# A change to a kernel

A Trainium2 kernel in raw Bass. Each change is traced through the code before it is run; then its result is given, and at the end why.

## The inputs

From the reference program:

~~~python
kernel_name = 'mk_gnn_ffn_d1_gnn_r8_162dd4'
~~~

The reference program's inputs, by name, type and shape:

~~~text
x: float32 [1250, 768]
src: int32 [21250]
dst: int32 [21250]
L0_gnn_W1: float32 [768, 2048]
L0_gnn_att_src1: float32 [4, 512]
L0_gnn_att_dst1: float32 [4, 512]
L0_gnn_b1: float32 [2048]
L0_gnn_W2: float32 [2048, 768]
L0_gnn_att_src2: float32 [1, 768]
L0_gnn_att_dst2: float32 [1, 768]
L0_gnn_b2: float32 [768]
L0_ffn_Wr: float32 [768, 8]
L0_ffn_w1: float32 [8, 768, 384]
L0_ffn_w3: float32 [8, 768, 384]
L0_ffn_w2: float32 [8, 384, 768]
L0_ffn_s1: float32 [768, 384]
L0_ffn_s3: float32 [768, 384]
L0_ffn_s2: float32 [384, 768]
~~~

## The kernel

This version passes the check below. Parts that the changes do not touch are left out, as marked.

~~~python
from contextlib import ExitStack
import numpy as np
import concourse.bass as bass
from concourse import mybir
ALU = mybir.AluOpType
ACT = mybir.ActivationFunctionType
AX = mybir.AxisListType
F32 = mybir.dt.float32
F16 = mybir.dt.float16
BF16 = mybir.dt.bfloat16
I32 = mybir.dt.int32
U32 = mybir.dt.uint32
# ... lines 13 to 18 left out
def build(nc, x, src, dst, W1, as1, ad1, b1, W2, as2, ad2, b2, Wr, w1, w3, w2, s1, s3, s2, out):
    N, D = x.shape
    NE = src.shape[0]
    H, C = as1.shape
    E, _, INNER = w1.shape
    T = 125
    NT = N // T
    KD = D // 128
    CH = C // 128
    NCH = H * CH
# ... lines 29 to 42 left out
    NB = len(DB)
    NG = NB * (CH + 1)
# ... lines 45 to 103 left out
    H1O = [at(o + 8000 * b, [128, 2, 4, CH, T], F16) for b in range(2)]; o += 16000
# ... lines 105 to 115 left out
    HT = [at(o, [128, 2, NCH, T], F16) for o in (o_t, o_h1, o_h1 + 8000, o_y)]
# ... lines 117 to 165 left out
    b1c = small([128, NCH], F32)
    V2F = small([128, NCH, 2], F32)
    V2S = small([128, NCH, 2, 2], F16)
# ... lines 169 to 218 left out
    H1D = dram("h1_d", [NT, 128, 2, NCH, T], F16)
# ... lines 220 to 222 left out
    with ctx:
# ... lines 224 to 318 left out
        s_x2h = sem("x2T_hi")
        s_x2lo = sem("x2T_lo")
        s_wrl = sem("router_loaded")
        s_lg = sem("logits_done")
        s_lgm = sem("logits_shifted")
        s_pe = sem("probs_exp")
        s_wg = [sem(f"ffn_weights_loaded{q}") for q in range(3)]
        s_wgh = sem("ffn_weights_hi")
        s_wgl = sem("ffn_weights_lo")
        s_gdn = sem("gate_done")
        s_udn = sem("up_done")
        s_sg = sem("silu_made")
        s_gx = sem("gate_times_up")
        s_ah = sem("act_hi")
        s_alo = sem("act_lo")
        s_s3 = sem("scores_split")
        s_s3t = sem("scores_transposed")
        s_s3c = sem("scores_rows_made")
        s_sd3 = sem("shared_down_done")
        s_sdc = sem("shared_copied")
        s_sdr = sem("shared_added")
        s_rr = sem("rank_rows_done")
        s_rk = sem("rank_rows_used")
        s_ind = sem("slots_onehot_made")
        s_tk = sem("token_table_done")
        s_tok = sem("token_table_made")
        s_xg = [sem(f"rows_gathered{b}") for b in range(XGN)]
        s_xgt = sem("rows_transposed")
        s_xgh = sem("rows_hi")
        s_xgl = sem("rows_lo")
        s_ed = sem("expert_down_done")
        s_yo = sem("expert_rows_made")
        s_tkf = sem("slot_numbers_made")
        s_wsl = sem("slot_weights_made")
        s_ysc = [sem(f"expert_rows_added_to_out{b}") for b in range(4)]
        s_fin = sem("x2_and_shared_stored")
        block = ctx.enter_context(nc.Block())
        def w1_use(h, k):
            return KD * (h - 1) + k
        def w1_in(h, k):
            if h == 0:
                return W1F[:, k, :], s_wst[0], 16
            u = w1_use(h, k)
            return WST[:, u % 2, 0:C], s_wst[u % 2], 16 * (u // 2 + 1 + (1 - u % 2))
        def step(h, b, i):
            return NT * (NB * h + b) + i
        def ht_use(j):
            return (HT[0], s_ht[0], 16) if j == 0 else (HT[1 + (j - 1) % 3], s_ht[1 + (j - 1) % 3], 16 * (1 + (j - 1) // 3))
        def max_row(h):
            return ROWM[:, :] if 0 < h < H else ROW[:, 0, :]
        def bank2(j):
            return (0, 2, 6)[j % 3]
# ... lines 371 to 385 stand in the diff
                return range(g - 8, g - 7) if g >= 8 else range(0)
            if h == H - 1:
                return range(min(7 + g, NCH), min(8 + g, NCH))
            return range(0)
        HALF = 2304
        ROWS = (slice(0, 112), slice(112, T))
        def ffn_weights(n):
            if n == 0:
                return s1, s3, s2
            return w1[n - 1], w3[n - 1], w2[n - 1]
        @block.sync
        def _(sp):
            sp.dma_start(ED[:, 0], src.rearrange("(a q p) -> q a p", a=2, p=T)).then_inc(s_edges, 16)
            sp.dma_start(ED[:, 1], dst.rearrange("(a q p) -> q a p", a=2, p=T)).then_inc(s_edges, 16)
            for n, (a, b) in enumerate(PIECES):
                for r in ROWS:
                    sp.dma_start(XA[r, a:b, :], x[T * a:T * b, :].rearrange("(i p) d -> p i d", p=T)[r]
                                 ).then_inc(s_x[n], 16)
            sp.dma_start(W1F[:, :, :], W1[:, 0:C].rearrange("(k p) c -> p k c", p=128)).then_inc(s_wst[0], 16)
            with nc.allow_non_contiguous_dma(reason="one small column load"):
                sp.dma_start(b1c[:, :], b1.rearrange("(c p) -> p c", p=128)).then_inc(s_bias, 16)
            def load_w(u, view):
                sp.wait_ge(s_wl, KD + max(u - 1, 0))
                sp.dma_start(WST[:, u % 2, :], view).then_inc(s_wst[u % 2], 16)
            def load_w1(h):
                load_al(h)
                load_w1_rows(h, range(KD))
            def load_al(h):
                if h:
                    sp.wait_ge(s_hl, NT * h)
                for r in ROWS:
                    n = r.stop - r.start
                    sp.dma_start(AR1[r, 0, :], as1[h:h + 1, :].to_broadcast([n, C])).then_inc(s_arep, 16)
                    sp.dma_start(AR1[r, 1, :], ad1[h:h + 1, :].to_broadcast([n, C])).then_inc(s_arep, 16)
            def load_w1_rows(h, ks):
                for k in ks:
                    load_w(w1_use(h, k), W1[128 * k:128 * k + 128, C * h:C * h + C])
            def store_xt(i):
                sp.wait_ge(s_xtl, i + 1)
                sp.dma_start(XTD[i], XTR[:, i % 3].rearrange("p a k n -> p (a k n)")).then_inc(s_xts[i % 3], 16)
            def slot_uses(v):
                return 16 * (v // 3 + 1)
            def load_xt(h, i):
                v = NT + NT * h + i
                if v - 3 < NT:
                    sp.wait_ge(s_xts[v % 3], slot_uses(v - 3))
                else:
                    sp.wait_ge(s_proj, v - 3 - NT + 1)
                if h == 0:
                    sp.wait_ge(s_xts[i % 3], slot_uses(i))
                sp.dma_start(XTR[:, v % 3].rearrange("p a k n -> p (a k n)"), XTD[i]).then_inc(s_xts[v % 3], 16)
            def load_v2(ch):
                if ch >= 3:
                    sp.wait_ge(s_vp, 2 * (ch - 2))
                sp.dma_start(WV[ch % 3][:, :], W2[128 * ch:128 * ch + 128, :]).then_inc(s_w2g[ch % 3], 16)
            load_al(0)
            sp.dma_start(A2R[:, 0, :], as2.to_broadcast([128, D])).then_inc(s_a2v, 16)
# ... lines 443 to 450 left out
            for ch in range(3 + NT, NCH):
# ... lines 452 to 465 left out
            def load_masks(h, t):
                u = (NT // 2) * (h - 1) + t
                if u < 2:
                    sp.wait_ge(s_mu, NT)
                else:
                    sp.wait_ge(s_mu, NT * (1 + (u - 2) // (NT // 2)) + 2 * ((u - 2) % (NT // 2)) + 2)
                for r in ROWS:
                    sp.dma_start(MSKL[u % 2][r, :, :],
                                 MSKD[2 * t:2 * t + 2].rearrange("j p n -> p j n")[r]).then_inc(s_ml[u % 2], 16)
            def chain_shift(h):
                sp.wait_ge(s_aac, h + 1)
                sp.dma_start(AAD[h], TR[:, :]).then_inc(s_aad, 16)
                sp.wait_ge(s_aad, 16 * (h + 1))
                if h:
                    sp.wait_ge(s_p1, NT * NB * h)
                    sp.wait_ge(s_p2, NT * NB * h)
                for r in ROWS:
                    sp.dma_start(ROW[r, :, :].rearrange("p a n -> p (a n)"),
                                 AAD[h:h + 1].rearrange("o a n -> o (a n)").to_broadcast([r.stop - r.start, 2 * N])
                                 ).then_inc(s_rows, 16)
            def store_h1(k):
                h, b = divmod(k, NB)
                j0, nj = TB[b].start, len(TB[b])
                sp.wait_ge(s_y6, CH * (k + 1))
                for part in range(2):
                    sp.dma_start(H1D[j0:j0 + nj, :, part, CH * h:CH * h + CH, :].rearrange("j p c n -> p j (c n)"),
                                 H1O[k % 2][:, part, 0:nj, :, :].rearrange("p j c n -> p j (c n)")
                                 ).then_inc(s_h1s[k % 2], 16)
            load_w1(1)
            sp.wait_ge(s_vp, 2 * NCH)
            chain_row(0)
            for i in range(3):
                load_xt(1, i)
            for j in range(NT):
                sp.wait_ge(s_mm, j + 1)
                for r in ROWS:
                    sp.dma_start(MSKD[j, r], MSK[r, j % 2, :]).then_inc(s_ms[j % 2], 16)
            for i in range(3, 6):
                load_xt(1, i)
            chain_shift(0)
            for i in range(6, NT):
                load_xt(1, i)
            for b in range(2):
                sp.wait_ge(s_ms[b], 32 * (NT // 2))
            def load_w2(ch):
                if ch == 0:
                    sp.wait_ge(s_mu, NT * H)
                if ch >= 3:
                    sp.wait_ge(s_w2l, ch - 2)
                u = NCH + ch
                sp.dma_start(W2G[u % 3][:, :], W2[128 * ch:128 * ch + 128, :]).then_inc(s_w2g[u % 3], 16)
            for h in range(H):
                if h + 1 < H:
                    if h:
                        store_h1(NB * h - 1)
                        for i in range(3, NT):
                            load_xt(h + 1, i)
# ... lines 523 to 528 stand in the diff
                        load_al(h + 2)
                        load_w1_rows(h + 2, range(2))
                    load_masks(h + 1, 3)
                    load_masks(h + 1, 4)
                    if h + 2 < H:
                        load_w1_rows(h + 2, range(2, KD))
                    chain_shift(h + 1)
                    if h + 2 < H:
                        for t in range(2):
                            load_masks(h + 2, t)
                    else:
# ... lines 540 to 546 stand in the diff
                    else:
                        for ch in range(3, 7):
                            load_w2(ch)
                    store_h1(NB * h + 1)
                else:
                    for ch in range(7, 10):
                        load_w2(ch)
                    store_h1(NB * h - 1)
                    for ch in range(10, 14):
                        load_w2(ch)
                    store_h1(NB * h)
                    for ch in range(14, NCH):
                        load_w2(ch)
            def load_ht(j):
                place, arrived, value = ht_use(j)
                if j == 0:
                    sp.wait_ge(s_h1s[(NB * H - 3) % 2], 32 * ((NB * H - 3) // 2 + 1))
                    sp.wait_ge(s_h1s[(NB * H - 4) % 2], 32 * ((NB * H - 4) // 2 + 1))
                    sp.wait_ge(s_p6, NT * NB * H)
                elif j == 1:
                    sp.wait_ge(s_a2, NB * H - 1)
                    sp.wait_ge(s_h1s[(NB * H - 2) % 2], 32 * ((NB * H - 2) // 2 + 1))
                elif j == 2:
                    sp.wait_ge(s_a2, NB * H)
                    sp.wait_ge(s_h1s[(NB * H - 1) % 2], 32 * ((NB * H - 1) // 2 + 1))
                elif j >= 4:
                    sp.wait_ge(s_pj2, j - 2)
                sp.dma_start(place[:, :, :, :].rearrange("p a c n -> p (a c n)"),
                             H1D[j].rearrange("p a c n -> p (a c n)")).then_inc(arrived, 16)
            load_ht(0)
            store_h1(NB * H - 2)
            load_ht(1)
            sp.wait_ge(s_w2l, NCH)
            for t in range(2):
                load_masks(H, t)
            store_h1(NB * H - 1)
            chain_row(H)
            load_ht(2)
            load_ht(3)
            for t in range(2, 5):
                load_masks(H, t)
            load_ht(4)
            chain_shift(H)
            for j in range(5, NT):
                load_ht(j)
            sp.wait_ge(s_pj2, NT)
            for r in ROWS:
                sp.dma_start(B2R[r, :], b2.rearrange("(o d) -> o d", o=1).to_broadcast([r.stop - r.start, D])
                             ).then_inc(s_bias, 16)
            for j in range(NT):
                for r in ROWS:
                    sp.dma_start(X2[r, j, :], x[T * j:T * j + T, :][r]).then_inc(s_xr[j], 16)
            sp.wait_ge(s_p4, NT * NB * (H + 1))
            def weight_part(n, q):
                w = ffn_weights(n)[q]
                place = WG0 if n == 0 and q < 2 else WG
                sp.dma_start(place[:, HALF * q:HALF * q + HALF].rearrange("p (k i) -> p k i", i=w.shape[1]),
                             w.rearrange("(k p) i -> p k i", p=128)).then_inc(s_wg[q], 16)
            weight_part(0, 0)
            weight_part(0, 1)
            def store_xn(i):
                sp.wait_ge(s_xn2, i + 1)
                for r in ROWS:
                    sp.dma_start(XND[T * i:T * i + T, :][r], XN2[r, i % 2, :]).then_inc(s_xns[i % 2], 16)
            for i in range(NT - 1):
                store_xn(i)
            sp.wait_ge(s_at2, NT)
# ... lines 614 to 631 left out
        def _(pool):
# ... lines 633 to 656 left out
            for ch in range(NCH):
# ... lines 658 to 739 left out
        def _(act):
# ... lines 741 to 751 left out
            def h_hi(h, i):
                act.wait_ge(s_proj, NT * h + i + 1)
                if h >= 2 and i == 0:
                    act.wait_ge(s_att, NG * (h - 1))
                A(HB[h % 2][:, i, 0, :], PS[0:T, 6 + i % 2, :], ACT.Copy, scale=1.0 / SW).then_inc(s_hh, 1)
# ... lines 757 to 770 left out
            for i in range(NT):
                h_hi(0, i)
                while k * NT < 2 * NCH * (i + 1):
# ... lines 774 to 797 left out
            def p_hi(h, b, i):
# ... lines 799 to 803 left out
                elif h:
                    act.wait_ge(s_att, NG * (h - 1) + (CH + 1) * (b + 1))
                if q == 0:
                    act.wait_ge(s_ctok, 1)
                A(P[:, i, 0, lo:lo + n], TMP[:, q % NTMP, 0:n], ACT.Copy).then_inc(s_p5, 1)
            p_made = [0] * (H + 1)
            def p_steps(h, n):
                for u in range(p_made[h], min(p_made[h] + n, NT * NB + 2)):
                    if u == 0:
                        p_branch(h, 0, 0)
                    if u + 1 < NT * NB:
                        p_branch(h, *divmod(u + 1, NT))
                    if u < NT * NB:
                        p_exp(h, *divmod(u, NT))
                    if 1 <= u <= NT * NB:
                        p_hi(h, *divmod(u - 1, NT))
                p_made[h] = min(p_made[h] + n, NT * NB + 2)
            def y_step(h, b, c):
                g = CH * h + c
                y = CH * (NB * h + b) + c
                n = DB[b][1]
                act.wait_ge(s_y1, y + 1)
                if y >= 1:
                    act.wait_ge(s_y3, y)
                if y == 0:
                    act.wait_ge(s_bias, 16)
                A(RB[:, 0:n], YB[:, y % 3, 0:n], ACT.Relu, bias=b1c[:, g:g + 1], scale=1.0 / SX
                  ).then_inc(s_yr, 1)
                A(YB[:, y % 3, 0:n], YB[:, y % 3, 0:n], ACT.Exp, bias=b1c[:, g:g + 1], scale=1.0 / SX
                  ).then_inc(s_y2, 1)
            def y_hi(h, b, c):
                k = NB * h + b
                y = CH * k + c
                n, nj = DB[b][1], len(TB[b])
                act.wait_ge(s_y3, y + 1)
                if c == 0 and k >= 2:
                    act.wait_ge(s_h1s[k % 2], 32 * (k // 2))
                    act.wait_ge(s_a2, k - 1)
                A(H1O[k % 2][:, 0, 0:nj, c, :], YB[:, y % 3, 0:n].rearrange("p (j n) -> p j n", n=T), ACT.Copy, scale=SX
                  ).then_inc(s_y5, 1)
            def w2_hi(ch):
                if ch == 9:
                    act.wait_ge(s_att, NG * (H - 1))
                u = NCH + ch
                act.wait_ge(s_w2g[u % 3], 16 * (u // 3 + 1))
                A(W2S[ch][:, 0, :], W2G[u % 3][:, :], ACT.Copy, scale=SW).then_inc(s_w2h, 1)
            for j in range(NT):
                act.wait_ge(s_mt, j + 1)
                if j >= 2:
                    act.wait_ge(s_ms[j % 2], 32 * (j // 2))
                    act.wait_ge(s_mu, j - 1)
                A(MSK[:, j % 2, :].rearrange("p (a i n) -> p a i n", a=2, n=T), blocks16(PH, T, 2 * (j % 3)),
                  ACT.Relu, bias=1.0, scale=-1.0).then_inc(s_act, 1)
                act.wait_ge(s_act, j + 1)
                A(MSK[:, j % 2, :], MSK[:, j % 2, :], ACT.Copy, scale=NEG).then_inc(s_mm, 1)
# ... lines 859 to 870 stand in the diff
                    if c >= 0:
                        y_step(h, b, c)
                    p_steps(h, cur // 2)
                    if h + 1 < H:
                        p_steps(h + 1, NEXT_STEPS[g] // 2)
                    if c >= 0:
                        y_hi(h, b, c)
                    p_steps(h, cur - cur // 2)
                    if h + 1 < H:
                        p_steps(h + 1, NEXT_STEPS[g] - NEXT_STEPS[g] // 2)
                    if h + 2 < H and g in W1_AT:
# ... lines 882 to 887 stand in the diff
                b = bank2(j)
                A(H2[j][:, 0, 0:D].rearrange("p (a n) -> p a n", a=2), PS[0:T, b:b + 2, 0:DH], ACT.Copy,
                  scale=1.0 / SW).then_inc(s_h2h, 1)
            act.wait_ge(s_wrl, 16)
            A(WRS[:, :, 0, :], WRG[:, :, :], ACT.Copy, scale=SW).then_inc(s_wh, 1)
            for j in range(NT):
                p_steps(H, P2_STEPS[j])
                h2_hi(j)
            assert p_made[H] == NT * NB + 2
            def x2t_hi(i):
                act.wait_ge(s_x2t, i + 1)
                b = 2 * (i % 2)
                A(X2T[:, 0, :, T * i:T * i + T].rearrange("p (a k) n -> p a k n", a=2),
                  PS[:, b:b + 2, 0:375].rearrange("p a (k n) -> p a k n", n=T), ACT.Copy).then_inc(s_x2h, 1)
            for j in range(NT):
                act.wait_ge(s_var, len(PIECES) + 1 + j)
                A(SD[:, j:j + 1], MV[:, j, 1:2], ACT.Sqrt).then_inc(s_sd, 1)
                if j:
                    x2t_hi(j - 1)
            def ffn_hi(n, q):
                act.wait_ge(s_wg[q], 16 * (n + 1))
                if n == 0:
                    act.wait_ge(s_at2, NT)
                if n >= 2 and q == 0:
                    if n == 2:
                        act.wait_ge(s_sd3, NT)
                    else:
                        act.wait_ge(s_ed, 4 * (n - 2))
                A(WS[n % 2][:, 0, HALF * q:HALF * q + HALF], (WG0 if n == 0 and q < 2 else WG)[:, HALF * q:HALF * q + HALF], ACT.Copy,
                  scale=SW).then_inc(s_wgh, 1)
            ffn_hi(0, 0)
            x2t_hi(NT - 1)
            ffn_hi(0, 1)
            ffn_hi(0, 2)
            act.wait_ge(s_lgm, 1)
            A(LG[:, :, :], LG[:, :, :], ACT.Exp).then_inc(s_pe, 1)
            def silu(n, w):
                act.wait_ge(s_gdn, n + 1)
                if n >= 2:
                    act.wait_ge(s_alo, n - 1)
                A(SG[:, n % 2, 0:w], PS[:, 6, 0:w], ACT.Silu, scale=1.0 / (SX * SW)).then_inc(s_sg, 1)
            def act_hi(n, dst_, w):
                act.wait_ge(s_gx, n + 1)
                A(dst_, SG[:, n % 2, 0:w], ACT.Copy).then_inc(s_ah, 1)
            for n in range(9):
                lo, w = BLK[n % 3]
                silu(n, w)
                act_hi(n, AB[:, 0, n // 3, lo:lo + w], w)
                if 1 <= n <= 3:
                    ffn_hi(1, n - 1)
            for j in range(NT):
                act.wait_ge(s_sd3, j + 1)
# ... lines 940 to 983 left out
        def _(dve):
# ... lines 985 to 1032 left out
            def h_lo(h, i):
                q = NT * h + i
                if i == 0:
                    dve.wait_ge(s_arep, 64 * (h + 1))
                dve.wait_ge(s_hh, q + 1)
                for a in range(2):
                    V.tensor_tensor_reduce(HB[h % 2][:, i, 1, :], PS[0:T, 6 + i % 2, :], AR1[:, a, :],
                                           1.0 / (SX * SW), 0.0, ALU.mult, ALU.add, AL[:, a, h, i:i + 1]
                                           ).then_inc(s_dve, 1)
                    made[0] += 1
                    dve.wait_ge(s_dve, made[0])
                V.scalar_tensor_tensor(HB[h % 2][:, i, 1, :], PS[0:T, 6 + i % 2, :], 1.0 / SW,
                                       HB[h % 2][:, i, 0, :], ALU.mult, ALU.subtract).then_inc(s_hl, 1)
# ... lines 1046 to 1054 left out
            for i in range(NT):
# ... lines 1056 to 1059 left out
                h_lo(0, i)
# ... lines 1061 to 1102 left out
            dve.wait_ge(s_va, 2 * NCH)
# ... lines 1104 to 1151 left out
            def p_steps(h, n):
                for u in range(p_made[h], min(p_made[h] + n, NT * NB + 2)):
                    if u < NT * NB:
                        p_leaky(h, *divmod(u, NT))
                    if 1 <= u <= NT * NB:
                        p_count(h, *divmod(u - 1, NT))
                    if 2 <= u:
                        p_lo(h, *divmod(u - 2, NT))
                p_made[h] = min(p_made[h] + n, NT * NB + 2)
            for j in range(NT):
                chain_max(0, j)
                if j % 3 == 2:
                    h_lo(1, j // 3)
            chain_shift(0)
            chain_shift_rows(0)
            def den_read(h, b):
                a = NG * h + (CH + 1) * b
                n = DB[b][1]
                dve.wait_ge(s_att, a + 1)
                V.reciprocal(RDEN[:, 0:n], PS[:, a % 4, 0:n]).then_inc(s_rd, 1)
            def att_read(h, b, c):
                a = NG * h + (CH + 1) * b + c + 1
                y = CH * (NB * h + b) + c
                n = DB[b][1]
                if c == 0:
                    dve.wait_ge(s_rd, NB * h + b + 1)
                dve.wait_ge(s_att, a + 1)
                if y >= 3:
                    dve.wait_ge(s_y6, y - 2)
                V.tensor_tensor(YB[:, y % 3, 0:n], PS[:, a % 4, 0:n], RDEN[:, 0:n], ALU.mult).then_inc(s_y1, 1)
            def y_elu(h, b, c):
                y = CH * (NB * h + b) + c
                n = DB[b][1]
                dve.wait_ge(s_y2, y + 1)
                V.scalar_tensor_tensor(YB[:, y % 3, 0:n], YB[:, y % 3, 0:n], -1.0, RB[:, 0:n], ALU.add,
                                       ALU.min).then_inc(s_y3, 1)
            def h1_lo(h, b, c):
                k = NB * h + b
                y = CH * k + c
                n, nj = DB[b][1], len(TB[b])
                dve.wait_ge(s_y5, y + 1)
                V.scalar_tensor_tensor(H1O[k % 2][:, 1, 0:nj, c, :], YB[:, y % 3, 0:n].rearrange("p (j n) -> p j n", n=T),
                                       SX, H1O[k % 2][:, 0, 0:nj, c, :], ALU.mult, ALU.subtract).then_inc(s_y6, 1)
            def a2_add(k):
                j0, nj = TB[k % NB].start, len(TB[k % NB])
                dve.wait_ge(s_a2, k + 1)
                if k:
                    dve.wait_ge(s_a2r, k)
                V.tensor_tensor(A2C[:, 2 * j0:2 * j0 + 2 * nj], A2C[:, 2 * j0:2 * j0 + 2 * nj], PS[0:T, 4, 0:2 * nj], ALU.add
                                ).then_inc(s_a2r, 1)
            def w2_lo(ch):
                dve.wait_ge(s_w2h, ch + 1)
# ... lines 1204 to 1215 stand in the diff
                    cur = CUR_STEPS[h][g]
                    if c < 0:
                        den_read(h, b)
                    else:
                        att_read(h, b, c)
                    if h + 1 < H and g == ROW_AT:
                        chain_row(h + 1)
                    if h + 1 < H and g == SHIFT_AT:
                        chain_shift_rows(h + 1)
                    p_steps(h, cur // 2)
                    if h + 1 < H:
                        p_steps(h + 1, NEXT_STEPS[g] // 2)
                    if c >= 0:
                        y_elu(h, b, c)
                    if c == 1 and NB * h + b:
                        a2_add(NB * h + b - 1)
                    if h + 1 < H and MAX_STEPS[g]:
                        for j in range(maxed, maxed + MAX_STEPS[g]):
                            chain_max(h + 1, j)
                        maxed += MAX_STEPS[g]
                        if maxed == NT:
                            chain_shift(h + 1)
                    p_steps(h, cur - cur // 2)
                    if h + 1 < H:
                        p_steps(h + 1, NEXT_STEPS[g] - NEXT_STEPS[g] // 2)
                    if c >= 0:
                        h1_lo(h, b, c)
                    if h + 2 < H and g in W1_AT:
# ... lines 1244 to 1249 stand in the diff
            V.tensor_scalar(AL[:, 1, H, :], A2C[:, 1:2 * NT:2], 1.0 / (SX * SW), None, ALU.mult).then_inc(s_a2r, 1)
            dve.wait_ge(s_a2r, NB * H + 1)
            chain_row(H)
            def h2_lo(j):
                dve.wait_ge(s_h2h, j + 1)
                b = bank2(j)
                V.memset(H2[j][:, 0, D:D + 1], 1.0).then_inc(s_h2l, 1)
                V.memset(H2[j][:, 1, D:D + 1], 0.0).then_inc(s_h2l, 1)
                V.scalar_tensor_tensor(H2[j][:, 1, 0:D].rearrange("p (a n) -> p a n", a=2),
                                       PS[0:T, b:b + 2, 0:DH], 1.0 / SW,
                                       H2[j][:, 0, 0:D].rearrange("p (a n) -> p a n", a=2), ALU.mult,
                                       ALU.subtract).then_inc(s_h2l, 1)
            dve.wait_ge(s_wh, KD * H + 1)
            V.scalar_tensor_tensor(WRS[:, :, 1, :], WRG[:, :, :], SW, WRS[:, :, 0, :], ALU.mult, ALU.subtract
                                   ).then_inc(s_wl, 1)
            h2_lo(0)
            for j in range(NT):
                chain_max(H, j)
            chain_shift(H)
            h2_lo(1)
            chain_shift_rows(H)
            for j in range(2, NT):
                p_steps(H, P2_STEPS[j])
                h2_lo(j)
            def x2t_lo(i):
                dve.wait_ge(s_x2h, i + 1)
                b = 2 * (i % 2)
                V.tensor_tensor(X2T[:, 1, :, T * i:T * i + T].rearrange("p (a k) n -> p a k n", a=2),
                                PS[:, b:b + 2, 0:375].rearrange("p a (k n) -> p a k n", n=T),
                                X2T[:, 0, :, T * i:T * i + T].rearrange("p (a k) n -> p a k n", a=2),
                                ALU.subtract).then_inc(s_x2lo, 1)
            for j in range(NT):
                dve.wait_ge(s_at2, j + 1)
                b = 4 + 2 * (j % 2)
                link(V.reciprocal(ZZ[:, j:j + 1], PS[0:T, b + 1, DH - 1:DH]))
                link(V.tensor_scalar(ZZ[:, j:j + 1], ZZ[:, j:j + 1], 1.0 / SX, None, ALU.mult))
                dve.wait_ge(s_xb, j + 1)
                link(V.scalar_tensor_tensor(X2[:, j, 0:DH + 1], PS[0:T, b, 0:DH + 1], ZZ[:, j:j + 1],
                                            X2[:, j, 0:DH + 1], ALU.mult, ALU.add))
                V.scalar_tensor_tensor(X2[:, j, DH + 1:D], PS[0:T, b + 1, 0:DH - 1], ZZ[:, j:j + 1],
                                       X2[:, j, DH + 1:D], ALU.mult, ALU.add).then_inc(s_x2, 1)
                dve.wait_ge(s_x2, j + 1)
                norm(X2, BS, MV, (j,), len(PIECES) + 1 + j)
                if j >= 2:
                    dve.wait_ge(s_x2t, j - 1)
                    dve.wait_ge(s_xns[j % 2], 32 * (j // 2))
                V.tensor_scalar(XN2[:, j % 2, :], X2[:, j, :], MV[:, j, 0:1], SD[:, j:j + 1], ALU.subtract,
                                ALU.mult).then_inc(s_xn2, 1)
                if j:
                    x2t_lo(j - 1)
            def ffn_lo(n, q):
# ... lines 1301 to 1437 left out
        def _(pe):
# ... lines 1439 to 1459 left out
            def proj(h, tiles=range(NT)):
                pe.wait_ge(s_wl, KD * (h + 1))
                for i in tiles:
                    v = NT + NT * h + i
                    pe.wait_ge(s_xts[v % 3], 16 * (v // 3 + 1))
                    if i == 0 and h == 0:
                        pe.wait_ge(s_xtl, NT)
                    if NT * h + i >= 2:
                        pe.wait_ge(s_hl, NT * h + i - 1)
                    for k in range(KD):
                        ins = mm3(PS[0:T, 6 + i % 2, :], lambda a: XTR[:, v % 3, a, k, :],
                                  lambda b: W1S[:, k, b, :], k == 0, k == KD - 1)
                    ins.then_inc(s_proj, 1)
            def chain_row(h):
                if h < H:
                    pe.wait_ge(s_hl, NT * (h + 1))
                else:
                    pe.wait_ge(s_a2r, NB * H + 1)
                nc.tensor.transpose(PS[0:NT, 5, 0:T], AL[:, 0, h, :], idf[0:T, 0:T]).then_inc(s_alt, 1)
            def chain_shift(h):
                pe.wait_ge(s_aa, h + 1)
                nc.tensor.transpose(PS[0:2 * NT, 5, 0:T], AA[:, :, :].rearrange("p a i -> p (a i)"),
                                    idf[0:T, 0:T]).then_inc(s_aat, 1)
            proj(0)
            chain_row(0)
            pe.wait_ge(s_ol, NT)
            pe.sem_inc(s_cm, 1)
            pe.sem_inc(s_gu, 1)
            with pe.Fori(0, NC // GC) as g:
                n = 0
                for c in range(GC):
                    pe.wait_ge(s_ce, 1 + GC * g)
                    for q, (kind, t) in enumerate(jobs[c]):
                        col = (t + GT * g) if kind == "e" else (KT + t + 2 * g)
                        if n % PG == 0:
                            pe.wait_ge(s_or, g * NJ + min(n + PG, NJ))
                        ins = M(PS[0:T, c, 0:KC], OL[:, bass.ds(col, 1), :], OR[:, n % RO, :], start=q == 0,
                                stop=q == len(jobs[c]) - 1)
                        ins.then_inc(s_cm, 1)
                        n += 1
            pe.wait_ge(s_cs, 1)
            M(PS[:, 7, 0:1], onesf[:, :], MX[:, 0:1], start=True, stop=True).then_inc(s_once, 1)
            pe.wait_ge(s_cs, 2)
            total = pe.value_load(flag[0:1, 0:1])
            with pe.If(total != TOTAL):
                with pe.Fori(0, NC) as c:
                    pe.wait_ge(s_gk, 2 * c + 1)
                    M(PS[0:T, 5, 0:KC], OL[:, 0, :], iok[:, :], start=True, stop=False)
                    with pe.Fori(0, KA // 2) as t:
                        for u in range(2):
                            pe.wait_ge(s_go, c * KA + 2 * t + u + 1)
                            M(PS[0:T, 5, 0:KC], OL[:, bass.ds(2 * t + u, 1), :], OR[:, u, :], start=False,
                              stop=False).then_inc(s_gu, 1)
                    M(PS[0:T, 5, 0:KC], OL[:, 0, :], iok[:, :], start=False, stop=True).then_inc(s_gd, 1)
            pe.wait_ge(s_ctok, 1)
            for j in range(NT):
                if j >= 3:
                    pe.wait_ge(s_mm, j - 2)
                b = 2 * (j % 3)
                for i in range(NT):
                    ins = nc.tensor.transpose(PH[0:T, col16(b, i):col16(b, i) + T], CT[:, i, T * j:T * j + T], idh[0:T, 0:T])
                ins.then_inc(s_mt, 1)
                if j % 3 == 2:
# ... lines 1523 to 1529 stand in the diff
                lo, n = DB[b]
                if a_ >= 4:
                    k0, c0 = divmod(a_ - 4, CH + 1)
                    if c0 == 0:
                        pe.wait_ge(s_rd, k0 + 1)
                    else:
                        pe.wait_ge(s_y1, CH * k0 + c0)
                else:
                    pe.wait_ge(s_mm, NT)
                for i in range(NT):
                    if c < 0:
                        pe.wait_ge(s_p6, step(h, b, i) + 1)
                        for part in range(2):
                            ins = M(PS[:, t, 0:n], ones[:, :], P[:, i, part, lo:lo + n],
                                    start=i == 0 and part == 0, stop=i == NT - 1 and part == 1)
                    else:
                        hb = HB[h % 2]
                        for pa, pb in ((0, 0), (0, 1), (1, 0)):
                            ins = M(PS[:, t, 0:n], hb[:, i, pa, 128 * c:128 * c + 128],
                                    P[:, i, pb, lo:lo + n], start=i == 0 and pa + pb == 0,
                                    stop=i == NT - 1 and pa == 1)
                        if c == CH - 1 and i < NT - 1:
                            ins.then_inc(s_pf, 1)
                ins.then_inc(s_att, 1)
            def al2(k):
                h, b = divmod(k, NB)
                pe.wait_ge(s_y6, CH * (k + 1))
                if k:
                    pe.wait_ge(s_a2r, k)
                for j in range(len(TB[b])):
                    for c in range(CH):
                        ins = mm3(PS[0:T, 4, 2 * j:2 * j + 2], lambda a: H1O[k % 2][:, a, j, c, :],
# ... lines 1562 to 1569 stand in the diff
                        al2(NB * h + b - 1)
                    if h + 1 < H and g == ROW_AT:
                        chain_row(h + 1)
# ... lines 1573 to 1578 stand in the diff
                if j < 2:
                    pe.wait_ge(s_y1, CH * NB * H - 2 + 2 * j)
                if j >= 3:
                    pe.wait_ge(s_h2l, 3 * (j - 2))
                b = bank2(j)
                for ch in range(NCH):
                    if j == 0:
                        pe.wait_ge(s_w2l, ch + 1)
                        if ch == NCH // 2:
                            al2(NB * H - 1)
                        if ch == NCH - 4:
                            chain_row(H)
                    for q in range(2):
                        ins = mm3(PS[0:T, b + q, 0:DH], lambda a: ht[:, a, ch, :],
                                  lambda r: W2S[ch][:, r, DH * q:DH * q + DH], ch == 0, ch == NCH - 1)
                ins.then_inc(s_pj2, 1)
                if j == 2:
                    chain_shift(H)
            def x2_T(i):
                pe.wait_ge(s_xn2, i + 1)
                if i >= 2:
                    pe.wait_ge(s_x2lo, i - 1)
                b = 2 * (i % 2)
                for k in range(KD):
                    ins = nc.tensor.transpose(PS[:, b + k // 3, T * (k % 3):T * (k % 3) + T],
                                              XN2[:, i % 2, 128 * k:128 * k + 128], idf[0:T, 0:T])
                ins.then_inc(s_x2t, 1)
            pe.wait_ge(s_aac, H + 1)
            pe.wait_ge(s_h2l, 3 * (NT - 1))
            for j in range(NT):
                if j >= 2:
                    pe.wait_ge(s_x2, j - 1)
                b = 4 + 2 * (j % 2)
                for i in range(NT):
                    if j == 0:
                        pe.wait_ge(s_h2l, 3 * (i + 1))
                    for b_ in range(NB):
                        if j == TB[b_].start:
                            pe.wait_ge(s_p6, step(H, b_, i) + 1)
                    for q, (lo, n) in enumerate(((0, DH + 1), (DH + 1, DH))):
                        ins = mm3(PS[0:T, b + q, 0:n], lambda a: P[:, i, a, T * j:T * j + T],
                                  lambda r: H2[i][:, r, lo:lo + n], i == 0, i == NT - 1)
                ins.then_inc(s_at2, 1)
                if j:
                    x2_T(j - 1)
            def logits(j):
                for k in range(KD):
                    ins = mm3(PS[0:T, 5, E * j:E * j + E], lambda a: X2T[:, a, k, T * j:T * j + T],
                              lambda r: WRS[:, k, r, :], k == 0, k == KD - 1)
                return ins
            pe.wait_ge(s_wl, KD * H + 1)
            pe.wait_ge(s_x2, NT - 1)
# ... lines 1631 to 1761 left out
~~~

## The check

Each version is built for the chip and then run in the instruction-level simulator with its race detector on. The run must end, and the outputs must be finite and agree with the reference within bounds. A version can fail by a data race, a semaphore race, a deadlock, NaN or inf, wrong values, a read of memory that it has not written, or a refusal by the build. The simulator fills memory that was never written with NaN and refuses most reads of bytes that still belong to an earlier tile.

## Change 1, to the kernel above

~~~diff
--- before.py
+++ after.py
@@ -371,15 +371,16 @@
         def mask_use(h, j):
             u = (NT // 2) * (h - 1) + j // 2
             return u % 2, 32 * (u // 2 + 1)
-        PJ_STEPS = [2, 1, 1, 0]
-        CUR_STEPS = [[3, 3, 2, 2, 2, 2, 2, 2, 0, 0, 0, 0, 0, 0, 0],
-                     [2, 2, 2, 2, 2, 2, 2, 0, 0, 0, 0, 0, 0, 0, 0],
-                     [2, 2, 2, 2, 2, 2, 2, 0, 0, 0, 0, 0, 0, 0, 0],
+        PJ_AT = CH
+        PJ_STEPS = [2, 1, 1]
+        CUR_STEPS = [[2, 2, 2, 2, 2, 0, 0, 0, 0, 0, 0, 0, 0, 0, 0],
+                     [2, 2, 2, 2, 2, 0, 0, 0, 0, 0, 0, 0, 0, 0, 0],
+                     [2, 2, 2, 2, 2, 0, 0, 0, 0, 0, 0, 0, 0, 0, 0],
                      [4, 4, 3, 3, 3, 3, 0, 0, 0, 0, 0, 0, 0, 0, 0]]
-        MAX_STEPS = [0, 0, 2, 2, 2, 2, 2, 0, 0, 0, 0, 0, 0, 0, 0]
-        NEXT_STEPS = [0, 0, 0, 0, 0, 0, 0, 0, 0, 0, 1, 2, 2, 2, 2]
-        W1_AT = {3: 0, 4: 1, 5: 2, 6: 3, 7: 4, 8: 5}
-        ROW_AT, SHIFT_AT = 1, 8
+        MAX_STEPS = [0, 0, 0, 0, 0, 0, 4, 3, 3, 0, 0, 0, 0, 0, 0]
+        NEXT_STEPS = [0, 0, 0, 0, 0, 0, 0, 0, 0, 0, 0, 2, 3, 3, 4]
+        W1_AT = {5: 0, 6: 1, 7: 2, 8: 3, 10: 4, 11: 5}
+        ROW_AT, SHIFT_AT = 5, 9
         P2_STEPS = [0, 0, 0, 0, 6, 6, 6, 6, 6, 2]
         def w2_at(h, g):
             if h == H - 2:
@@ -523,6 +524,7 @@
                     else:
                         for t in range(2):
                             load_masks(1, t)
+                    store_h1(NB * h)
                     chain_row(h + 1)
                     load_masks(h + 1, 2)
                     if h + 2 < H:
@@ -540,7 +542,6 @@
                         sp.dma_start(WRG[:, :, :], Wr.rearrange("(k p) e -> p k e", p=128)).then_inc(s_wrl, 16)
                         for ch in range(3):
                             load_w2(ch)
-                    store_h1(NB * h)
                     if h + 2 < H:
                         for i in range(3):
                             load_xt(h + 2, i)
@@ -859,12 +860,7 @@
                 if j % 3 == 2:
                     h_hi(1, j // 3)
             for h in range(H):
-                if h + 1 < H:
-                    for i in range(NT // 3 if h == 0 else 0, NT):
-                        h_hi(h + 1, i)
-                        p_steps(h, PJ_STEPS[h])
-                else:
-                    p_steps(h, 4)
+                p_steps(h, (12, 1, 1, 4)[h])
                 for g in range(NG):
                     b, c = g // (CH + 1), g % (CH + 1) - 1
                     cur = CUR_STEPS[h][g]
@@ -882,6 +878,10 @@
                         w1_hi(h + 2, (W1_AT[g],))
                     for ch in w2_at(h, g):
                         w2_hi(ch)
+                    if g == PJ_AT and h + 1 < H:
+                        for i in range(NT // 3 if h == 0 else 0, NT):
+                            h_hi(h + 1, i)
+                            p_steps(h, PJ_STEPS[h])
                 assert p_made[h] == NT * NB + 2
             def h2_hi(j):
                 act.wait_ge(s_pj2, j + 1)
@@ -1204,12 +1204,7 @@
                 V.scalar_tensor_tensor(W2S[ch][:, 1, :], W2G[(NCH + ch) % 3][:, :], SW, W2S[ch][:, 0, :], ALU.mult,
                                        ALU.subtract).then_inc(s_w2l, 1)
             for h in range(H):
-                if h + 1 < H:
-                    for i in range(NT // 3 if h == 0 else 0, NT):
-                        h_lo(h + 1, i)
-                        p_steps(h, PJ_STEPS[h])
-                else:
-                    p_steps(h, 4)
+                p_steps(h, (12, 1, 1, 4)[h])
                 maxed = 0
                 for g in range(NG):
                     b, c = g // (CH + 1), g % (CH + 1) - 1
@@ -1244,6 +1239,10 @@
                         w1_lo(h + 2, (W1_AT[g],))
                     for ch in w2_at(h, g):
                         w2_lo(ch)
+                    if g == PJ_AT and h + 1 < H:
+                        for i in range(NT // 3 if h == 0 else 0, NT):
+                            h_lo(h + 1, i)
+                            p_steps(h, PJ_STEPS[h])
             a2_add(NB * H - 1)
             dve.wait_ge(s_a2r, NB * H)
             link(V.tensor_scalar(AL[:, 0, H, :], A2C[:, 0:2 * NT:2], 1.0 / (SX * SW), None, ALU.mult))
@@ -1523,7 +1522,6 @@
                     proj(1, (j // 3,))
             pe.wait_ge(s_hl, NT + 3)
             chain_shift(0)
-            proj(1, range(NT // 3, NT))
             def att(h, b, c):
                 a_ = NG * h + (CH + 1) * b + c + 1
                 t = a_ % 4
@@ -1562,8 +1560,6 @@
                                   lambda r: V2S[:, CH * h + c, r, :], c == 0, c == CH - 1)
                 ins.then_inc(s_a2, 1)
             for h in range(H):
-                if h and h + 1 < H:
-                    proj(h + 1)
                 for g in range(NG):
                     b, c = g // (CH + 1), g % (CH + 1) - 1
                     if c == 1 and NB * h + b:
@@ -1573,6 +1569,8 @@
                     if h + 1 < H and g == SHIFT_AT:
                         chain_shift(h + 1)
                     att(h, b, c)
+                    if g == PJ_AT and h + 1 < H:
+                        proj(h + 1, range(NT // 3 if h == 0 else 0, NT))
             for j in range(NT):
                 ht, arrived, value = ht_use(j)
                 pe.wait_ge(arrived, value)
~~~

### Trace

1. The diff in order.
   - Tables: `PJ_AT = CH`; `PJ_STEPS`, `CUR_STEPS`, `MAX_STEPS`, `NEXT_STEPS`, `W1_AT`, `ROW_AT` 1→5 and `SHIFT_AT` 8→9 are re-timed.
   - SP: `store_h1(NB * h)` moves ahead of `chain_row(h + 1)` (H1O, `s_y6`, `s_h1s`).
   - SP: the old later call is removed.
   - ACT: the leading `h_hi` loop (banks 6/7, HB) becomes `p_steps(h, (12, 1, 1, 4)[h])`.
   - ACT: that loop goes to the end of trip `g == PJ_AT`.
   - DVE: the same two moves for `h_lo`.
   - PE: `proj(1, 3..)` and `proj(h + 1)` move after `att` of `g == PJ_AT`.

2. Constants. `PS[0:T, 6 + i % 2, :]` is read against C columns of one bank. The 15-entry tables give NG = 15 and the four rows give H = 4. `P2_STEPS` gives NT = 10. With C = 512, CH = 4 and NB = 3. `W1_AT` has six entries, so KD = 6. `PJ_AT` = 4 is block 0, c = 3. Trip g = 5 is block 1's denominator, g = 6 is its c = 0.

3. Do the step totals meet `assert p_made[h] == NT * NB + 2` = 32?
   - h = 0: 12 + 10 + 7·2 = 36, capped at 32.
   - h = 1, 2: `NEXT_STEPS` sum 12, + 1 + 10 + 10 = 33.
   - h = 3: 12 + 4 + 20 = 36.
   All reach 32. For the first denominator PE needs `s_p6` through step 9; DVE makes `p_lo` 9 at u = 11, the twelfth step. For h = 0 that is the initial 12. Closed by the count.

4. Does the later proj strand SP before the head loop? SP issues `load_xt(1, 6)` with v = 26, waiting `s_proj` ≥ 26 − 3 − 10 + 1 = 14, which is proj(1, 3). PE now does that after att(0, g = 4). Before it, att(0, 0..4) need `s_mm`, `s_p6`, `s_rd`; SP has issued `chain_shift(0)` by then. `y_hi` waits for an H1O store only at k ≥ 2. proj(1, 3) needs v = 23, already issued, and `s_hl` ≥ 12, met earlier. So SP unblocks.

5. Is HB[(h+1)%2] still being read when `h_hi(h + 1, 0)` writes it? `act.wait_ge(s_att, NG * (h - 1))` with the argument h + 1 is NG·h: all of head h − 1, the previous reader of that half. The att trips of head h use the other half. Banks 6/7 are held by `s_hl` ≥ NT·h + i − 1 before PE rewrites them, while att uses banks 0–3, al2 bank 4 and the chains bank 5. Since the Trainium skill's PSUM page calls for guarding by bank and quadrant, the separation is sufficient here.

6. Moved `store_h1(3h)`: it waits `s_y6` ≥ 4(3h + 1), raised by `h1_lo` in DVE trip g = 4 before the `h_lo` loop. For h = 1, SP first runs `load_xt(2, 3..9)`, the last waiting `s_proj` ≥ 27; PE reaches it after g = 4. `y_hi` of k = 3h + 2 needs store 3h, which is now earlier. No block arises here.

7. `chain_row(h + 1)` on PE at g = 5 waits `s_hl` ≥ NT(h + 2); DVE finishes those in its g = 4 trip, before `den_read` of g = 5. Good.

8. Next, head h = 0, trip g = 5, `W1_AT[5] = 0`. ACT runs `w1_hi(2, (0,))` and DVE runs `w1_lo(2, (0,))`. The bodies are left out, but `w1_in(2, 0)` gives u = `KD * (h - 1) + k` = 6, place WST[:, 0], semaphore `s_wst[0]`, value 16·(3 + 1 + 1) = 80. Where is that row issued? In SP's loop the order is:
   - `store_h1(NB * h)`
   - `chain_row(h + 1)`
   - `load_masks(h + 1, 2)`
   - then `load_al(h + 2)` and `load_w1_rows(h + 2, range(2))`.
   So row u = 6 follows `load_masks(1, 2)` in SP's program order.

9. What does `load_masks(1, 2)` wait for? u = 5·0 + 2 = 2, so the else branch: `s_mu` ≥ 10·(1 + 0) + 2·0 + 2 = 12. Who raises `s_mu`? `load_masks` with u < 2 waits for NT after head 0's maxima, and `load_w2(0)` waits `NT * H`, so it counts one per `chain_max`. Reaching 12 needs chain_max(1, 0) and (1, 1). Their body is left out; their calls on DVE are printed: `for j in range(maxed, maxed + MAX_STEPS[g])`.

10. When do those run now? `MAX_STEPS` is 0 for g = 0..5 and 4 at g = 6. So the first `chain_max(1, ·)` belongs to DVE's g = 6 trip, after DVE's g = 5 `w1_lo(2, (0,))`. In the version before, `MAX_STEPS[2] = 2` preceded `W1_AT` 3, so SP's wait was satisfied first.

11. Could another path supply row 6? Before the loop only `load_w1(1)` runs, loading uses u = 0..5. `load_w1_rows(2, range(2))` is the only SP issue printed for it, and `s_wst[0]` would stand at 16·(u = 0, 2, 4 plus W1F) = 64 at most, short of 80.

12. Could DVE escape if `w1_lo` did not wait? Trip g = 6 has c = 0, and `y_elu` comes before the `chain_max` block: it waits `s_y2` ≥ y + 1 with y = 4·1 + 0, so 5. ACT raises that in `y_step(0, 1, 0)` of its own g = 6, after `w1_hi(2, (0,))` of g = 5. So the ring holds through ACT alone: ACT waits for SP's row, SP waits for `s_mu` 12, DVE waits for ACT's `s_y2` before making it. The wait in `w1_lo` on ACT's half would close a second ring.

13. Remaining re-timing: `load_masks(1, 4)` needs `s_mu` ≥ 16, chain_max(1, 5) in g = 7, before row k = 2 is needed at the end of g = 7; DVE's g = 7 maxima precede its `w1_lo` there, and ACT's `y_step` precedes its `w1_hi`. That later part is consistent; only the g = 5 entry precedes its source. SHIFT at 9 follows the last max at g = 8.

14. Weighing. Buffers, banks and step totals look ordered. The ring of steps 8–12 rests on printed order in SP, ACT and DVE, and on `w1_hi` waiting for the value `w1_in` hands it, which is its evident use. It occurs on every schedule in head 0. The forecast is that the run stops with ACT at g = 5, SP at `load_masks(1, 2)` and DVE short of its first `chain_max(1, 0)`.

Verdict before the run: it deadlocks (chance of passing: 4 in 100).

### Result

The version deadlocked.

~~~text
DeadlockException: Deadlock detected!
simulate(): machine quiescent with 42 timeline(s) still parked — deadlock:
  core 0 I-1871: parked on SemWait { wait: SyncWait { sync_type: semaphore, id: 120, ant_name: Some("weights_in_slot0"), wait_mode: sem_ge_imm, wait_value: Some(80), wait_reg: None }, receive_overhead_ns: 8 }
  core 0 I-385: parked on SemWait { wait: SyncWait { sync_type: semaphore, id: 148, ant_name: Some("mask_used"), wait_mode: sem_ge_imm, wait_value: Some(12), wait_reg: None }, receive_overhead_ns: 0 }
  core 0 I-4556: parked on SemWait { wait: SyncWait { sync_type: semaphore, id: 122, ant_name: Some("weight_hi_made"), wait_mode: sem_ge_imm, wait_value: Some(13), wait_reg: None }, receive_overhead_ns: 7 }
  core 0 I-8294: parked on SemWait { wait: SyncWait { sync_type: semaphore, id: 153, ant_name: Some("shifts_made"), wait_mode: sem_ge_imm, wait_value: Some(2), wait_reg: None }, receive_overhead_ns: 29 }
[cut]
~~~

## Trying a fix

Steps 8 to 12 found it: `weights_in_slot0` 80, `mask_used` 12 and `weight_hi_made` 13 form the ring; the message is cut. Rows 0 and 1 need no mask, so they go first. Likely same slip: `w2_at` starts at g = 8, before `SHIFT_AT` 9.

~~~diff
--- before.py
+++ after.py
@@ -385,7 +385,7 @@
         def w2_at(h, g):
             if h == H - 2:
-                return range(g - 8, g - 7) if g >= 8 else range(0)
+                return range(g - 9, g - 8) if g >= 9 else range(0)
             if h == H - 1:
-                return range(min(7 + g, NCH), min(8 + g, NCH))
+                return range(min(6 + g, NCH), min(7 + g, NCH))
             return range(0)
         HALF = 2304
@@ -527,8 +527,8 @@
                     store_h1(NB * h)
                     chain_row(h + 1)
-                    load_masks(h + 1, 2)
                     if h + 2 < H:
                         load_al(h + 2)
                         load_w1_rows(h + 2, range(2))
+                    load_masks(h + 1, 2)
                     load_masks(h + 1, 3)
                     load_masks(h + 1, 4)
~~~

Rows 0 and 1 now wait only for `s_hl` and `s_wl` counts met before g = 5. Row 2 follows `s_mu` 16, made in DVE's g = 7 before `w1_lo`; row 5's load needs `s_wl` 16, met before g = 9. Six W2 rows in head 2 and ten in head 3 still make 16. SP's `load_w2` sits behind `chain_shift(3)`, whose `s_aac` likely comes from `chain_shift_rows`. Left-out bodies remain the main risk. Chance of passing: 84 in 100.

The patched version passed the check.

The run confirms that the patched version ends with correct outputs; it was not run on a chip. The patch cures the fault and keeps the new tables, but starts the W2 chunks one trip later. The `w2_at` edits rest on a guess at left-out lines and were not tested alone. The forecast's "wait only" leaves out calls still ahead on SP, among them `store_h1(0)`, whose `s_y6` 4 is made in `g = 4`, and `chain_row(1)`, whose SP body is left out and whose DVE call stands in `g = 5` before `w1_lo`.

## Why change 1 failed

The deciding rule comes from the code: a queue stops at its own `wait_ge`, so a load must not sit behind a wait that its own consumer holds back. Before the change `MAX_STEPS[2]` was 2 and `W1_AT` began at 3, so the mask uses came first. A chip would hang too (not run); the Trainium skill's page on debugging hangs lists unsatisfiable semaphore waits as a cause.

The trace in hindsight. The forecast was right, and steps 8 to 12 decided it. Their numbers recount correctly, as do the step totals 36, 33 and 36, and `s_proj` 14 and 27.

Step 13 goes too far in saying that only the `g = 5` entry precedes its source. For h = 2, `w2_at` still makes ACT and DVE convert W2 chunk 0 at `g = 8`. SP issues `load_w2(0)` only after its `chain_shift(3)`, whose `s_aac` 4 likely comes from DVE's `chain_shift_rows(3)` at `g = 9` (body left out). That would be a second ring. The failing run did not reach it, and the patched version starts those chunks at `g = 9`, so no run shows whether it was real.

Steps 8, 9 and 12 rested on left-out bodies of `w1_hi`, `w1_lo` and `chain_max`. The message settles the waits on 80 and 13, and so the "second ring" of step 12: DVE is likely the engine parked on `weight_hi_made`, before it reaches `y_elu` of `g = 6`. The pass of the patched version agrees with step 13 on the later W1 rows, whose trips it leaves as they were.

To carry over. When trip tables move work among engines, check for each load on an in-order queue the waits placed ahead of it. The counts they need must come from work that does not wait, directly or through its place in a queue, for the instruction that consumes the load.
